# A change to a kernel

A Trainium2 kernel in raw Bass. Each change is traced through the code before it is run; then its result is given, and at the end why.

## The inputs

The reference program's inputs, by name, type and shape:

~~~text
x: float32 [12500, 32]
src: int32 [200000]
dst: int32 [200000]
edge_attr3_2x32: float32 [200000, 2, 32]
L0_gnn_W_l_in: float32 [64, 32]
L0_gnn_b_l_in: float32 [64]
L0_gnn_W_r_in: float32 [64, 32]
L0_gnn_W_l_out: float32 [32, 64]
L0_gnn_b_l_out: float32 [32]
L0_gnn_W_r_out: float32 [32, 64]
L1_gnn_W1: float32 [32, 32]
L1_gnn_b1: float32 [32]
L1_gnn_W2s: float32 [32, 64]
L1_gnn_b2s: float32 [64]
L1_gnn_W2d: float32 [32, 64]
L1_gnn_b2d: float32 [64]
L1_gnn_attn: float32 [1, 2, 32]
~~~

## The kernel

This version passes the check below. Parts that the changes do not touch are left out, as marked.

~~~python
import concourse.bass as bass
from concourse import mybir
from concourse.alu_op_type import AluOpType as ALU
from contextlib import ExitStack
F32 = mybir.dt.float32
I32 = mybir.dt.int32
BF16 = mybir.dt.bfloat16
F16 = mybir.dt.float16
ACT = mybir.ActivationFunctionType
AX = mybir.AxisListType
DVE_ENGINE = [mybir.EngineType.DVE]
SP_ENGINE = [mybir.EngineType.SP]
# ... lines 13 to 16 left out
WINDOW = 128
SLOTS = 4
SG = 2
ST = SG * K
IG = SLOTS * SG
F = 32
HID = 64
H = 2
ROW = HID + H
PART = 7
BEFORE = 3
# ... lines 28 to 39 left out
ALL_HIGHS = 100
BANK = 512
RING = 4
LEAD = 2
QUARTERS = 4
# ... lines 45 to 49 left out
    for span, tiles, per_block in CLASSES:
        yield span, slice(tile, tile + tiles), pieces_of(span)
        tile += tiles
def piece_range(pieces):
    own = [tiles for _, tiles, n in class_ranges() if n == pieces]
    return slice(own[0].start, own[-1].stop)
class Head:
    def __init__(self):
        self.blocks, self.units, self.items = [], [], []
        tile = 0
        for span, tiles, per_block in CLASSES:
            pieces = pieces_of(span)
            size = span * ALL_HIGHS // pieces
            for _ in range(tiles // per_block):
                block, first = len(self.blocks), len(self.units)
                step = 2 if pieces == 1 else 1
                assert per_block % step == 0 and per_block * span <= P
                for t in range(tile, tile + per_block, step):
                    item = len(self.items)
                    banks = [(item, i, (i * pieces + piece) * size) for i in range(step) for piece in range(pieces)]
                    self.items.append({"tiles": list(range(t, t + step)), "span": span, "first": len(self.units),
                                       "last": len(self.units) + len(banks) // 2 - 1})
                    for u in range(len(banks) // 2):
                        self.units.append({"banks": banks[2 * u:2 * u + 2], "block": block, "span": span,
                                           "column": (t - tile) * span, "size": size, "pieces": pieces,
                                           "highs": slice(2 * u * ALL_HIGHS // pieces, (2 * u + 2) * ALL_HIGHS // pieces)})
                self.blocks.append({"tile": tile, "tiles": per_block, "span": span, "columns": per_block * span,
                                    "first": first, "end": len(self.units)})
                tile += per_block
        self.first_blocks = sum(block["tile"] < FIRST_TILES for block in self.blocks)
class Plan:
    def __init__(self, head, read, blocks):
        self.read, self.blocks = read, head.blocks[:blocks]
        self.first_unit = head.blocks[read]["first"]
# ... lines 84 to 100 stand in the diff
                length = 4
# ... lines 102 to 111 stand in the diff
        self.add_at.setdefault(after + 2, []).append(b)
    def tiles(self, count):
        whole, at, adds, n, done = sum(self.weight), {}, {}, 0, 0
        for u, w in enumerate(self.weight):
            done += w
            while n < count * ST and done * (count * ST + 12) >= whole * (n + 12):
                at.setdefault(u, []).append(divmod(n, ST))
                if n % ST == ST - 1:
                    adds.setdefault(u + 1, []).append(n // ST)
                n += 1
        assert n == count * ST
        return at, adds
def sizes(n_nodes, n_edges):
    iters = -(-n_edges // (GROUP * IG))
    groups = iters * IG
    rows = groups // K
    chunks = -(-(n_nodes + WINDOW) // GROUP)
# ... lines 129 to 133 left out
class Link:
    def __init__(self, engine, sem):
        self.engine, self.sem, self.count, self.base = engine, sem, 0, 0
# ... lines 137 to 142 left out
    def after(self, total):
# ... lines 144 to 146 left out
def build(nc, x, src, dst, edge_attr, wl_in, bl_in, wr_in, wl_out, bl_out, wr_out,
          w1, b1, w2s, b2s, w2d, b2d, attn, out):
    N, E = x.shape[0], src.shape[0]
    IT, G, J, NCH = sizes(N, E)
    LONG = K * GROUP
    NK = NCH * K
# ... lines 153 to 165 left out
    with ExitStack() as whole:
        def sb(name, shape, dt=F32, ctx=whole):
            return ctx.enter_context(nc.sbuf_tensor(name, shape, dt))
# ... lines 169 to 174 left out
        def new_sem(ctx, name):
            sem = ctx.enter_context(nc.semaphore(name))
            spent.append(sem.num)
# ... lines 178 to 185 left out
        iota = sb("iota", [P, WINDOW])
# ... lines 187 to 205 left out
        head = Head()
# ... lines 207 to 210 left out
        COUNTS = NK * P
# ... lines 212 to 214 left out
        at = COUNTS
        head_key, at = scratch[:, at:at + HT], at + HT
        head_low, at = scratch[:, at:at + HT], at + HT
        count_up, at = scratch[:, at:at + WIDEST * NK // 2].bitcast(F16), at + WIDEST * NK // 2
        sums, at = scratch[:, at:at + 2 * F].rearrange("p (w f) -> p w f", w=2), at + 2 * F
        places, at = scratch[:, at:at + 2 * WINDOW].rearrange("p (w q) -> p w q", w=2), at + 2 * WINDOW
        lows, at = scratch[:, at:at + RING * P].bitcast(BF16).rearrange("p (i w q) -> p i w q", i=RING, w=2), at + RING * P
# ... lines 222 to 229 left out
        BIG_W = 2 * F + 2 * ROW
        w_big, add_big = (nodes[:, :, :, :].rearrange("p c k f -> p (c k f)")[:, i * BIG_W:(i + 1) * BIG_W]
                          for i in range(2))
        with ExitStack() as ctx:
# ... lines 234 to 254 left out
            steps = scratch[:, 3 * LONG:4 * LONG]
# ... lines 256 to 262 left out
            ps_s = ctx.enter_context(nc.psum_tensor("ps_starts", [P, 2, 512], F32))
# ... lines 264 to 315 left out
            def _(pool):
                pool.iota(iota_i[:, :], [[1, P]], base=0, channel_multiplier=0).then_inc(iotas, 1)
                pool.iota(pid_i[:, :], [[0, 1]], base=0, channel_multiplier=1).then_inc(iotas, 1)
# ... lines 319 to 324 left out
                pool.iota(count_i, [[1, WIDEST * NK]], base=0, channel_multiplier=0).then_inc(within_made, 1)
                pool.wait_ge(within_made, 3)
                for i, (span, _, per_block) in enumerate(CLASSES):
                    pool.iota(spread_i[:, i, 0:per_block * span].rearrange("p (t d) -> p t d", d=span),
                              [[1, per_block], [0, span]], base=0, channel_multiplier=-1).then_inc(within_made, 1)
                    pool.iota(within_i[:, i, 0:per_block * span].rearrange("a (t d) -> a t d", d=span),
                              [[0, per_block], [1, span]], base=0, channel_multiplier=0).then_inc(within_made, 1)
# ... lines 332 to 340 left out
            def _(sp):
# ... lines 342 to 345 left out
                for rows, values, landed, pads in loads:
# ... lines 347 to 349 left out
                    sp.dma_start(rows[FULLJ:FULLJ + 1, 0:RESTJ],
                                 values[FULLJ * LONG:E].rearrange("(j q) -> j q", q=RESTJ)).then_inc(landed, 16)
# ... lines 352 to 377 left out
            def _(act):
                tile, b = 0, 0
                act.wait_ge(pads_set, 3)
                for span, tiles, per_block in CLASSES:
                    blocks = tiles // per_block
# ... lines 383 to 407 left out
                act.activation(table_a[0:3 * F, 0:2 * CLASS_COLUMNS], nothing.to_broadcast([3 * F, 2 * CLASS_COLUMNS]),
                               ACT.Copy).then_inc(zeroed, 1)
# ... lines 410 to 429 left out
            def _(dve):
# ... lines 431 to 487 left out
                for span, tiles, per_block in CLASSES:
                    blocks = tiles // per_block
# ... lines 490 to 496 left out
                for span, tiles, per_block in CLASSES:
                    blocks = tiles // per_block
# ... lines 499 to 504 left out
                for pieces in (2, 4):
                    own = piece_range(pieces)
# ... lines 507 to 519 left out
                for pieces in (1, 2, 4):
                    own = piece_range(pieces)
# ... lines 522 to 541 left out
                for i, (span, tiles, per_block) in enumerate(CLASSES):
                    blocks = tiles // per_block
                    columns = head_rel[0:per_block * span, b:b + blocks]
# ... lines 545 to 627 left out
                pe.wait_ge(w_copied, 1)
                pe.matmul(ps_w[0:HID, 2, P - 1:P], w_in_t[3 * F:4 * F, :], b_out[3 * F:4 * F, 0:1], start=True, stop=True)\
                  .then_inc(bias_seen, 1)
                pe.wait_ge(bad_ready, 1)
                pe.transpose(ps_b[0:1, 0:P], worst[:, :], ident[:, :]).then_inc(bad_turned, 1)
        TURN, APART = 150, 32
        def segment_sum_pass(tag, table_dram, values, carry, plan, store):
            done = plan.blocks[-1]["tile"] + plan.blocks[-1]["tiles"]
            assert not store or TURN + APART * (NCH - 1) + 2 < plan.end_unit - plan.first_unit
# ... lines 637 to 643 stand in the diff
                counts = scratch[:, 0:COUNTS].bitcast(BF16).rearrange("p (w a q) -> p w a q", w=2, a=NK)
                ring = e_tab[:, :, :, :].rearrange("p g k h -> p (g k h)").bitcast(BF16)
                cells = ring[:, 0:RING * WIDEST * NK].rearrange("p (i q) -> p i q", i=RING)
                ps_c = [ctx.enter_context(nc.psum_tensor(f"{tag}_ps_c{i}", [P, 2, 512], F32)) for i in range(3)]
                ps_d = ctx.enter_context(nc.psum_tensor(f"{tag}_ps_d", [P, 512], F32))
                ps_s = ctx.enter_context(nc.psum_tensor(f"{tag}_ps_s", [P, 512], F32))
                sem = lambda n: new_sem(ctx, f"{tag}_{n}")
                gathered = by_slot[tag]
                def slot_sums(i, g):
# ... lines 653 to 660 stand in the diff
                        "summed_up", "windowed", "head_added", "onehot_ready", "summed", "tail_added", "turned", "placed",
                        "quarter_used", "distant", "lent_ready"))
# ... lines 663 to 669 stand in the diff
                    for i in range(EARLY if store else 0, slots):
                        s = i % SLOTS
                        if i >= SLOTS:
                            pool.wait_ge(summed, i - SLOTS + 1)
                        pool.sem_inc(opened, 1)
                        for t in range(ST):
                            g, k = (n0 + i) * SG + t // K, t % K
                            pool.indirect_dma_start(
                                out=gath[:, s, t, 0:F], out_offset=None, in_=table_dram,
                                in_offset=bass.IndirectOffsetOnAxis(ap=src_idx[:, g, k:k + 1], axis=0),
                            ).then_inc(gathered[s], 16)
                @block.sync
                def _(sp):
                    for b in range(len(plan.blocks) if store else 0):
                        sp.wait_ge(kept, kept_before(b))
                        sp.dma_start(count_dram[b, :, :], counts[:, b % 2, :, :].rearrange("p a q -> p (a q)"))\
                          .then_inc(stored[b % 2], 16)
                    if store:
# ... lines 688 to 701 stand in the diff
                        for part in range(3):
                            for h, rows in enumerate(halves):
                                if part:
# ... lines 705 to 711 stand in the diff
                            g, k = (n0 + i) * SG + t // K, t % K
                            far = act.activation(onehot[:, i % 2, t, :], iota[:, :], ACT.Square,
                                                 bias=dst_rel[:, g, k:k + 1], scale=-1.0)
                        far.then_inc(distant, 1)
# ... lines 716 to 730 stand in the diff
                                           .rearrange("f (p k) -> f k p", k=K),
# ... lines 732 to 764 stand in the diff
                            m.then_inc(counted, 1)
                        c, odd = divmod(step - TURN + 2, APART)
                        if store and 0 <= c < NCH and not odd:
                            if c:
                                pe.wait_ge(placed, c)
                            for k in range(K):
                                m = pe.matmul(ps_s[3 * F:4 * F, k * P:(k + 1) * P], values[:, c * K + k, :], ident[:, :],
# ... lines 772 to 801 stand in the diff
                                if i < lent:
                                    pe.wait_ge(lent_ready, i + 1)
                                else:
                                    pe.wait_ge(onehot_ready, i - lent + 1)
                                if i >= 2:
                                    pe.wait_ge(tail_added, (i - 1) * SG)
                                pe.wait_ge(gathered[i % SLOTS], (i // SLOTS + 1) * 16 * ST)
                            m = pe.matmul(slot_sums(i, t // K), gath[:, i % SLOTS, t, 0:F],
# ... lines 810 to 813 left out
                def _(dve):
                    def make_onehot(i):
                        if i >= 2:
                            dve.wait_ge(summed, i - 1)
                        dve.tensor_tensor(
                            onehot[:, i % 2, :, :], wide(iota[:, :], 1, [P, ST, WINDOW]),
                            wide(dst_rel[:, (n0 + i) * SG:(n0 + i + 1) * SG, :].rearrange("p g k -> p (g k)"), 2,
                                 [P, ST, WINDOW]), ALU.is_equal).then_inc(onehot_ready, 1)
                    def make_cells(n):
                        item = head.items[n]
                        if n - RING >= plan.first_item:
                            dve.wait_ge(counted, head.items[n - RING]["last"] + 1 - plan.first_unit)
                        first, both = item["tiles"][0], len(item["tiles"])
                        for i, tile in enumerate(item["tiles"]):
                            width = item["span"] * NK
                            d = dve.tensor_scalar(cells[:, n % RING, i * width:(i + 1) * width], count_up[:, 0:width],
                                                  head_key[:, tile:tile + 1], None, ALU.is_equal)
                        if both == 2:
                            d = dve.tensor_tensor(lows[:, n % RING, :, :], wide(count_up[:, 0:P], 1, [P, 2, P]),
                                                  wide(head_low[:, first:first + 2], 2, [P, 2, P]), ALU.is_equal)
                        else:
                            d = dve.tensor_scalar(lows[:, n % RING, 0, :], count_up[:, 0:P],
                                                  head_low[:, first:first + 1], None, ALU.is_equal)
                        d.then_inc(cells_made, 1)
                    if not read:
                        unused = scratch[:, 0:COUNTS].rearrange("p (c q) -> p c q", q=P // 2)
                        dve.memset(unused[:, :, 56:], 0.0).then_inc(padded, 1)
                    for part in range(0 if store else 2):
                        for h, rows in enumerate(halves):
                            dve.wait_ge(cut, part * len(halves) + h + 1)
                            dve.tensor_tensor(values[:, rows, :], values[:, rows, :],
                                              parts[:, rows, part * F:(part + 1) * F], ALU.subtract).then_inc(less, 1)
                    made, starts, heads_added, tails_added = plan.first_item, [], 0, 0
# ... lines 847 to 854 stand in the diff
                            dve.wait_ge(cut, step // 4 + 1)
                            part = step // 4
# ... lines 857 to 877 stand in the diff
                            dve.tensor_tensor(to, to, ps_s[2 * F:3 * F, 0:WINDOW], ALU.add).then_inc(head_added, 1)
                            heads_added += 1
                        for i, t in taken.get(step, ()):
                            if t == 0 and lent <= i + 1 < slots:
                                make_onehot(i + 1)
                        for i in adds.get(step, ()):
                            if i % SLOTS == 0:
                                last = min(G, (n0 + i + SLOTS) * SG)
# ... lines 886 to 889 left out
                            for g in range(SG):
                                if not store and tails_added:
                                    dve.wait_ge(tail_added, tails_added)
                                elif i >= 2 or g:
                                    dve.wait_ge(tail_added, i * SG + g if g else (i - 1) * SG)
                                if not store and heads_added:
                                    dve.wait_ge(head_added, heads_added)
                                to = table_a[place_of(i), bass.ds(starts[i % SLOTS * SG + g], WINDOW)]
                                dve.tensor_tensor(to, to, slot_sums(i, g), ALU.add).then_inc(tail_added, 1)
# ... lines 899 to 992 left out
        def general_scores():
            gathered = alone["scores"]
            with ExitStack() as ctx:
                near = sb("general_dst", [P, ST], F32, ctx)
                sem = lambda n: new_sem(ctx, f"ge_{n}")
                asked, dst_in, indices, opened, link_sem, scored, stored = map(sem, (
# ... lines 999 to 1001 left out
                def _(sp):
                    with only_if_general(sp):
# ... lines 1004 to 1007 left out
                        sp.dma_start(e_dram.rearrange("(g p k) h -> p g (k h)", p=P, k=K),
                                     general_e.rearrange("p g k h -> p g (k h)")).then_inc(stored, 16)
                        sp.wait_ge(stored, 16)
# ... lines 1011 to 1044 left out
        def general_softmax():
            with ExitStack() as ctx:
                number = sb("general_number", [P, 1], F32, ctx)
                first = sb("general_first", [P, 1], F32, ctx)
# ... lines 1049 to 1055 left out
                number_in, link_sem, stats_ready, stored, begun = map(
                    sem, ("number_in", "link", "stats_ready", "stored", "begun"))
# ... lines 1058 to 1061 left out
                def _(sp):
                    with only_if_general(sp):
# ... lines 1064 to 1072 left out
                        sp.dma_start(nd_dram.rearrange("(b p) c -> p b c", p=P), stats[:, :, :]).then_inc(stored, 16)
                        sp.wait_ge(stored, 16)
# ... lines 1075 to 1083 left out
                def _(pool):
                    with only_if_general(pool):
                        pool.iota(idx_buf[:, 0, 0:1], [[0, 1]], base=0, channel_multiplier=1).then_inc(number_in, 1)
                @block.vector
                def _(dve):
                    link = Link(dve, link_sem)
                    with only_if_general(dve):
# ... lines 1091 to 1094 left out
                        for which, s in enumerate(passes):
                            with dve.Fori(0, J) as q:
                                dve.tensor_copy(number[:, :], first[:, :]).then_inc(s["asked"], 1)
# ... lines 1098 to 1100 left out
                                with dve.Fori(0, NB) as b:
# ... lines 1102 to 1107 left out
                                    sums = stats[:, bass.ds(b, 1), H:2 * H].rearrange("p b h -> p (b h)")
# ... lines 1109 to 1112 left out
                                    op, kept = (ALU.add, sums) if which else (ALU.max, tops)
                                    done(dve, dve.tensor_reduce(found[:, :], val, AX.X, op), s["found"], step)
                                    done(dve, dve.tensor_tensor(kept, kept, found[:, :], op), s["kept"], step)
                                    done(dve, dve.tensor_scalar(number[:, :], number[:, :], float(P), None, ALU.add),
                                         s["stepped"], step)
                        sums = stats[:, :, H:2 * H]
# ... lines 1119 to 1121 left out
        def messages():
            gathered = alone["messages"]
            def fill(ctx, asked):
                near = sb("general_near", [P, ST], F32, ctx)
                exps = sb("general_exps", [P, ST, H], F32, ctx)
                weight = sb("general_weight", [P, ST, H], F32, ctx)
                sem = lambda n: new_sem(ctx, f"gm_{n}")
                near_in, indices, opened, filled, r_in, link_sem, less, exp_done, centred, msg_exp = map(sem, (
# ... lines 1130 to 1134 left out
                def on_sync(sp, n, left):
                    sp.dma_start(near[:, :], dcol_dram[:, bass.ds(n * ST, ST)]).then_inc(near_in, 16)
                    for g in range(SG):
                        parts = min(P, max(0, left - g * GROUP) // K)
# ... lines 1139 to 1153 left out
                def on_scalar(act, n):
                    act.wait_ge(less, n + 1)
# ... lines 1156 to 1158 left out
                def on_vector(dve, n):
# ... lines 1160 to 1173 left out
                    dve.tensor_scalar(exps[:, :, :], exps[:, :, :], 0.0, None, ALU.min).then_inc(less, 1)
# ... lines 1175 to 1179 left out
                    dve.tensor_tensor(heads(en), heads(en), over(weight[:, :, :]), ALU.mult).then_inc(centred, 1)
# ... lines 1181 to 1183 left out
                    dve.tensor_tensor(heads(en), heads(en), over(weight[:, :, :]), ALU.mult).then_inc(filled, 1)
# ... lines 1185 to 1189 left out
        parts = sb("parts", [P, NK, 3 * F], BF16, early)
        segment_sum_pass("sum_x", x, flat_nodes, flat_rest, Plan(head, 0, head.first_blocks), True)
        general_sum("all_x", F, table_a, E, gathering("all_x", x, F), 3 * F)
        with ExitStack() as ctx:
            at, y_sb = 0, flat_rest
            columns, at = scratch[0:F + 1, at:at + BIG_W], at + BIG_W
# ... lines 1196 to 1274 left out
            def _(dve):
# ... lines 1276 to 1292 left out
                dve.tensor_copy(columns[F:F + 1, F:2 * F], w_node[F:F + 1, 2 * ROW:2 * ROW + F]).then_inc(rows_made, 1)
                dve.tensor_reduce(row_mean[:, 1:2], w1_twice[:, :], AX.X, ALU.add)
                dve.wait_ge(rows_made, 1)
                dve.tensor_reduce(row_mean[0:F + 1, 0:1], columns[:, F:2 * F], AX.X, ALU.add).then_inc(means_summed, 1)
# ... lines 1297 to 1305 left out
                dve.tensor_copy(columns[:, 2 * F:], w_node[:, 0:2 * ROW]).then_inc(columns_made, 1)
# ... lines 1307 to 1328 left out
            def _(sp):
# ... lines 1330 to 1336 left out
                sp.wait_ge(last_stored, head.first_blocks // 2 * 16)
# ... lines 1338 to 1341 left out
        with ExitStack() as ctx:
            BUFS = 4
# ... lines 1344 to 1348 left out
            (pads_set, rows_loaded, places_made, places_stored, projected, squared, var_ready, sqrt_done, rec_done,
             taken) = map(sem, ("pads_set", "rows_loaded", "places_made", "places_stored", "projected", "squared",
                                "var_ready", "sqrt_done", "rec_done", "taken"))
            stored = [sem(f"stored{i}") for i in range(BUFS)]
# ... lines 1353 to 1359 left out
            def _(pe):
                for c in range(NCH):
                    if c >= 4:
                        pe.wait_ge(taken, c - 3)
# ... lines 1364 to 1382 left out
            def _(dve):
                def finish(c):
# ... lines 1385 to 1387 left out
                    if c >= BUFS:
                        dve.wait_ge(stored[c % BUFS], c // BUFS * 32)
# ... lines 1390 to 1397 left out
                    t.then_inc(taken, 1)
# ... lines 1399 to 1406 left out
            def _(pool):
# ... lines 1408 to 1416 left out
                for c in range(K):
                    pool.tensor_scalar(placed[:, c * GROUP:(c + 1) * GROUP].rearrange("j (k p) -> j k p", k=K),
                                       dst_rows[:, c * GROUP:(c + 1) * GROUP].rearrange("j (p k) -> j k p", k=K),
                                       float(2 * WINDOW), -1.0, ALU.min, ALU.max).then_inc(places_made, 1)
# ... lines 1421 to 1425 left out
            def _(sp):
# ... lines 1427 to 1429 left out
                for c in range(NCH):
# ... lines 1431 to 1435 left out
                    sp.wait_ge(taken, c + 1)
                    for which, table in enumerate((fs_dram, fd_dram)):
                        sp.dma_start(table[c * GROUP:(c + 1) * GROUP, :].rearrange("(p k) f -> p (k f)", k=K),
                                     fsd[:, c % BUFS, which, :, :].rearrange("p k f -> p (k f)")).then_inc(stored[c % BUFS], 16)
                sp.wait_ge(places_stored, 32)
                for i in range(BUFS):
                    sp.wait_ge(stored[i], (NCH + BUFS - 1 - i) // BUFS * 32)
# ... lines 1443 to 1445 left out
        with ExitStack() as ctx:
            def take(at, *shape):
                size = 1
# ... lines 1449 to 1474 left out
            weight = sb("weight", [P, SLOTS, ST * H], F32, ctx)
            bias = sb("bias", [P, SLOTS, ST * H], F32, ctx)
            total = sb("total", [P, SLOTS, ST * H], F32, ctx)
            ends = sb("ends", [P, 4], F32, ctx)
# ... lines 1479 to 1487 left out
            ps_s = ctx.enter_context(nc.psum_tensor("ps_s", [P, K, P], F32))
            ps_r = ctx.enter_context(nc.psum_tensor("ps_r", [P, 512], F32))
            def sem(n):
                return new_sem(ctx, f"e_{n}")
# ... lines 1492 to 1502 left out
            loaded = [sem(f"loaded{s}") for s in range(SLOTS)]
            (multiplied, top_ready, bias_ready, exp_done, sum_ready, rec_ready, msg_ready, oh_msg_ready, summed,
             added) = map(sem, ("multiplied", "top_ready", "bias_ready", "exp_done", "sum_ready", "rec_ready",
# ... lines 1506 to 1509 left out
            def walk(engine, before, step, lag=LAG):
# ... lines 1511 to 1513 left out
                while it < IT:
# ... lines 1515 to 1522 left out
                    end = it
# ... lines 1524 to 1548 left out
            def after(n, least):
# ... lines 1550 to 1555 left out
            def _(sp):
                AHEAD = LAG - 1
                starts = []
                def load_dst(part):
                    first = part * PART * IG * GROUP
# ... lines 1561 to 1576 left out
                def step(m, n, s, piece):
# ... lines 1578 to 1583 left out
                    if exists(n, 0):
# ... lines 1585 to 1591 left out
                        for g in range(SG):
                            parts = P
                            if isinstance(n, int):
                                parts = min(P, max(0, E - (n * SG + g) * GROUP) // K)
# ... lines 1596 to 1714 left out
            def _(act):
                def make_onehot(to, n):
                    places = dst_rel[:, bass.ds(n * SG, SG), :].rearrange("p g k -> p (g k)")
# ... lines 1718 to 1749 left out
            def _(dve):
# ... lines 1751 to 1758 left out
                def before(it, messages=True):
# ... lines 1760 to 1765 left out
                    if isinstance(n, int):
# ... lines 1767 to 1772 left out
                        first = n * SG
                    else:
                        base[0] = None
                        first = (n - 3) * SG
# ... lines 1777 to 1779 left out
                def step(m, n, s, piece):
# ... lines 1781 to 1800 left out
                    if m is not None:
                        if after(m, 1):
                            dve.wait_ge(scored, m)
                        for g in range(SG):
                            dve.wait_ge(spread[g], m + 1)
                            parts = lrelu[:, g * K:(g + 1) * K, :].rearrange("p t (h f) -> p t h f", h=H)
# ... lines 1807 to 1812 left out
                    if m is not None:
                        dve.wait_ge(masked, (m + 1) * (SG * H))
                        dve.wait_ge(spread_used[SG - 1], m + 1)
                        to = e_tab[:, bass.ds(m * SG + BEFORE, SG), :, :].rearrange("p g k h -> p (g k h)")
# ... lines 1817 to 1820 left out
                    if exists(n, 1):
                        first = K if m is not None else 0
# ... lines 1823 to 1825 left out
                    if exists(n, 3):
                        dve.wait_ge(summed, n - 2)
                        for g in range(SG):
# ... lines 1829 to 1832 left out
                            to = table_a[0:HID, bass.ds(starts[j], WINDOW)]
# ... lines 1834 to 2062 left out
def kernel(**inputs):
# ... lines 2064 to 2068 left out
    for name in _INS:
        a = np.ascontiguousarray(inputs[name])
        arrays[f"in_{name}"] = a
        args.append(nc.dram_tensor(f"in_{name}", a.shape, mybir.dt.from_np(a.dtype), kind="ExternalInput").ap())
# ... lines 2073 to 2075 left out
~~~

## The check

Each version is built for the chip and then run in the instruction-level simulator with its race detector on. The run must end, and the outputs must be finite and agree with the reference within bounds. A version can fail by a data race, a semaphore race, a deadlock, NaN or inf, wrong values, a read of memory that it has not written, or a refusal by the build. The simulator fills memory that was never written with NaN and refuses most reads of bytes that still belong to an earlier tile.

## Change 1, to the kernel above

~~~diff
--- before.py
+++ after.py
@@ -84,17 +84,23 @@
         self.first_item = head.units[self.first_unit]["banks"][0][0]
         self.end_unit = head.blocks[blocks - 1]["end"]
         self.end_item = head.units[self.end_unit - 1]["banks"][1][0] + 1
-        self.products, self.parts_at, self.window_at, self.add_at, self.unit_at = {}, {}, {}, {}, {}
-        self.weight = [2350.0] * (QUARTERS * read)
-        for b in range(read):
-            for i in range(QUARTERS):
-                self.products.setdefault(b * QUARTERS + i, []).append((b, i, QUARTERS))
-            self.ends(b, (b + 1) * QUARTERS)
-        for u in range(self.first_unit, self.end_unit):
-            self.unit_at[len(self.weight)] = u
-            self.weight.append(2 * (head.units[u]["size"] / 2.4 + 20.0))
-        for b in range(read, blocks):
-            after = QUARTERS * read + head.blocks[b]["end"] - self.first_unit
+        self.order, self.products, self.parts_at, self.window_at, self.add_at, self.units_at = [], {}, {}, {}, {}, {}
+        if read:
+            self.mixed(head, blocks)
+        else:
+            self.counted(head, blocks)
+        self.place = {b: j for j, b in enumerate(self.order)}
+        self.steps = len(self.weight) + 8
+        self.made_by, units = [], 0
+        for step in range(self.steps + LEAD):
+            units += len(self.units_at.get(step, ()))
+            self.made_by.append(units)
+    def counted(self, head, blocks):
+        self.order = list(range(blocks))
+        self.weight = [self.cost(head, u) for u in range(self.end_unit)]
+        self.units_at = {u: [u] for u in range(self.end_unit)}
+        for b in range(blocks):
+            after = head.blocks[b]["end"]
             if b + 1 < blocks:
                 length = head.blocks[b + 1]["end"] - head.blocks[b]["end"] - 2
             else:
@@ -102,10 +108,37 @@
             for i in range(length):
                 self.products.setdefault(after + i, []).append((b, i, length))
             self.ends(b, after + length + 1)
-        for step in range(QUARTERS * read, len(self.weight)):
+        for step in range(len(self.weight)):
             for _, _, length in self.products.get(step, ()):
                 self.weight[step] += 66.0 * ALL_HIGHS / length
-        self.steps = len(self.weight) + 8
+    def mixed(self, head, blocks):
+        own = blocks - self.read
+        self.weight = [66.0 * ALL_HIGHS / QUARTERS] * (QUARTERS * self.read) + [0.0]
+        begin, c = 0, 0
+        for r in range(self.read + 1):
+            step = r * QUARTERS
+            if c < own and (c + 1) * self.read <= r * own:
+                b = self.read + c
+                first, end = head.blocks[b]["first"], head.blocks[b]["end"]
+                for u in range(first, end):
+                    at = begin + (u - first) * (step - 1 - begin) // (end - first)
+                    self.units_at.setdefault(at, []).append(u)
+                    self.weight[at] += self.cost(head, u)
+                self.products.setdefault(step, []).append((b, 0, 1))
+                self.weight[step] += 66.0 * ALL_HIGHS
+                self.order.append(b)
+                self.ends(b, step + 1)
+                begin, c = step, c + 1
+            if r < self.read:
+                for i in range(QUARTERS):
+                    self.products.setdefault(step + i, []).append((r, i, QUARTERS))
+                self.order.append(r)
+                self.ends(r, step + QUARTERS)
+        assert c == own and max(len(units) for units in self.units_at.values()) <= 2
+    def cost(self, head, u):
+        return 2 * (head.units[u]["size"] / 2.4 + 20.0)
+    def buffer(self, b):
+        return b % 2 if not self.read else int(b >= self.read)
     def ends(self, b, after):
         self.parts_at.setdefault(after, []).append(b)
         self.window_at.setdefault(after + 1, []).append(b)
@@ -637,7 +670,7 @@
             n0, slots = done // ST, IT * SLOTS - done // ST
             taken, adds = plan.tiles(slots)
             read = plan.read
-            lent = sum(1 for step in range(QUARTERS * read) for i, t in taken.get(step, ()) if t == 0)
+            lent = slots if read else 0
             def kept_before(b):
                 return head.blocks[b]["end"] - plan.first_unit
             with ExitStack() as ctx:
@@ -653,8 +686,8 @@
                     return ps_s[i % 2 * F:(i % 2 + 1) * F, g * WINDOW:(g + 1) * WINDOW]
                 def place_of(i):
                     return slice(i % 2 * F, (i % 2 + 1) * F) if store else slice(2 * F, 3 * F)
-                def product_of(b):
-                    return ps_c[1][:, 1, 0:3 * F] if b < read and b % 2 else ps_d[:, 0:3 * F]
+                def product_of(j):
+                    return ps_d[:, j % 2 * 3 * F:(j % 2 + 1) * 3 * F]
                 opened, padded, cells_made, counted, kept, cut, less, multiplied, summed_up, windowed, \
                     head_added, onehot_ready, summed, tail_added, turned, placed, quarter_used, distant, lent_ready = map(sem, (
                         "opened", "padded", "cells_made", "counted", "kept", "cut", "less", "multiplied",
@@ -663,7 +696,7 @@
                 stored = [sem("stored0"), last_stored]
                 halves = [slice(i * NK // 2, (i + 1) * NK // 2) for i in range(2)]
                 cuts = 3 if store else 3 * len(halves)
-                loaded = [sem(f"loaded{q}") for q in range(2 * QUARTERS)]
+                loaded = [sem(f"loaded{q}") for q in range(QUARTERS)]
                 block = ctx.enter_context(nc.Block())
                 @block.gpsimd
                 def _(pool):
@@ -688,14 +721,14 @@
                         sp.wait_ge(stored[0], (len(plan.blocks) + 1) // 2 * 16)
                     for b in range(read):
                         for i in range(QUARTERS):
-                            if b >= 2 and i == QUARTERS - 1:
-                                sp.wait_ge(multiplied, b - 1)
-                            elif b >= 2:
-                                sp.wait_ge(quarter_used, (b - 2) * (QUARTERS - 1) + i + 1)
+                            if b and i == QUARTERS - 1:
+                                sp.wait_ge(multiplied, plan.place[b - 1] + 1)
+                            elif b:
+                                sp.wait_ge(quarter_used, (b - 1) * (QUARTERS - 1) + i + 1)
                             rows = slice(NK * i // QUARTERS, NK * (i + 1) // QUARTERS)
-                            sp.dma_start(counts[:, b % 2, rows, :].rearrange("p a q -> p (a q)"),
+                            sp.dma_start(counts[:, 0, rows, :].rearrange("p a q -> p (a q)"),
                                          count_dram[b, :, rows.start * P:rows.stop * P])\
-                              .then_inc(loaded[b % 2 * QUARTERS + i], 16)
+                              .then_inc(loaded[i], 16)
                 @block.scalar
                 def _(act):
                     if not store:
@@ -705,7 +738,7 @@
                                     act.wait_ge(less, (part - 1) * len(halves) + h + 1)
                                 act.activation(parts[:, rows, part * F:(part + 1) * F], values[:, rows, :], ACT.Copy)\
                                    .then_inc(cut, 1)
-                    for i in range(lent):
+                    def lend_onehot(i):
                         if i >= 2:
                             act.wait_ge(summed, i - 1)
                         for t in range(ST):
@@ -716,15 +749,36 @@
                         act.wait_ge(distant, i + 1)
                         act.activation(onehot[:, i % 2, :, :], onehot[:, i % 2, :, :], ACT.Relu,
                                        bias=unit_col[:, 0:1], scale=-2.0).then_inc(lent_ready, 1)
+                    def keep(u):
+                        unit = head.units[plan.first_unit + u]
+                        b, q, d = unit["block"], unit["size"], unit["span"]
+                        w = plan.buffer(b)
+                        if read and b > read:
+                            act.wait_ge(multiplied, plan.place[b - 1] + 1)
+                        elif not read and b >= 2:
+                            act.wait_ge(multiplied, b - 1)
+                            act.wait_ge(stored[w], b // 2 * 16)
+                        elif not read:
+                            act.wait_ge(padded, 1)
+                        act.wait_ge(counted, u + 1)
+                        if unit["pieces"] == 1:
+                            to = counts[:, w, :, unit["column"]:unit["column"] + 2 * d]\
+                                .rearrange("p a (h d) -> p h a d", h=2)
+                        else:
+                            to = counts[:, w, unit["highs"], unit["column"]:unit["column"] + d]\
+                                .rearrange("p (h a) d -> p h a d", h=2)
+                        act.activation(to, ps_c[u % 3][:, :, 0:q].rearrange("p h (d a) -> p h a d", d=d),
+                                       ACT.Copy).then_inc(kept, 1)
                     if store:
                         act.activation(parts[:, :, 0:F], values, ACT.Copy).then_inc(cut, 1)
-                    for u, unit in enumerate(head.units[plan.first_unit:plan.end_unit]):
-                        b, q, d = unit["block"], unit["size"], unit["span"]
-                        if store and u in (4, 8):
-                            act.wait_ge(less, u // 4)
-                            part = u // 4
+                    for i in range(min(lent, 1)):
+                        lend_onehot(i)
+                    for step in range(plan.steps):
+                        if store and step in (4, 8):
+                            act.wait_ge(less, step // 4)
+                            part = step // 4
                             act.activation(parts[:, :, part * F:(part + 1) * F], carry, ACT.Copy).then_inc(cut, 1)
-                        c, odd = divmod(u - TURN, APART)
+                        c, odd = divmod(step - TURN, APART)
                         if store and 0 <= c < NCH and not odd:
                             act.wait_ge(turned, c + 1)
                             act.activation(table_a[3 * F:4 * F, c * GROUP:(c + 1) * GROUP]
@@ -732,33 +786,20 @@
                                            ps_s[3 * F:4 * F, :].rearrange("f (k p) -> f k p", k=K), ACT.Identity,
                                            bias=b_out[3 * F:4 * F, 0:1])\
                                .then_inc(placed, 1)
-                        if b >= 2:
-                            act.wait_ge(multiplied, b - 1)
-                            if store:
-                                act.wait_ge(stored[b % 2], b // 2 * 16)
-                        else:
-                            act.wait_ge(padded, 1)
-                        act.wait_ge(counted, u + 1)
-                        if unit["pieces"] == 1:
-                            to = counts[:, b % 2, :, unit["column"]:unit["column"] + 2 * d]\
-                                .rearrange("p a (h d) -> p h a d", h=2)
-                        else:
-                            to = counts[:, b % 2, unit["highs"], unit["column"]:unit["column"] + d]\
-                                .rearrange("p (h a) d -> p h a d", h=2)
-                        act.activation(to, ps_c[u % 3][:, :, 0:q].rearrange("p h (d a) -> p h a d", d=d),
-                                       ACT.Copy).then_inc(kept, 1)
+                        for u in plan.units_at.get(step, ()):
+                            keep(u - plan.first_unit)
+                        for i, t in taken.get(step, ()):
+                            if t == 0 and i + 1 < lent:
+                                lend_onehot(i + 1)
                 @block.tensor
                 def _(pe):
                     for step in range(plan.steps):
-                        if step in plan.unit_at:
-                            unit = head.units[plan.unit_at[step]]
-                            u = plan.unit_at[step] - plan.first_unit
+                        for at in plan.units_at.get(step, ()):
+                            unit, u = head.units[at], at - plan.first_unit
                             q = unit["size"]
                             pe.wait_ge(cells_made, unit["banks"][1][0] + 1 - plan.first_item)
                             if u >= 3:
                                 pe.wait_ge(kept, u - 2)
-                            elif read and u == 1:
-                                pe.wait_ge(summed_up, read // 2 * 2)
                             for h, (item, i, at) in enumerate(unit["banks"]):
                                 m = pe.matmul(ps_c[u % 3][:, h, 0:q], lows[:, item % RING, i, :],
                                               cells[:, item % RING, at:at + q], start=True, stop=True)
@@ -772,30 +813,29 @@
                                               start=True, stop=True)
                             m.then_inc(turned, 1)
                         for b, i, length in plan.products.get(step, ()):
+                            j = plan.place[b]
                             if i == 0:
                                 if b >= read:
                                     pe.wait_ge(kept, kept_before(b))
-                                if i == 0 and b == 0:
+                                if j == 0:
                                     pe.wait_ge(cut, cuts)
-                                if b > read:
-                                    pe.wait_ge(summed_up, b)
-                                elif b >= 2:
-                                    pe.wait_ge(summed_up, b - 1)
+                                if j >= 2:
+                                    pe.wait_ge(summed_up, j - 1)
                             if b < read:
-                                pe.wait_ge(loaded[b % 2 * QUARTERS + i], b // 2 * 16 + 16)
+                                pe.wait_ge(loaded[i], b * 16 + 16)
                             for a in range(NK * i // length, NK * (i + 1) // length):
-                                m = pe.matmul(product_of(b), counts[:, b % 2, a, :], parts[:, a, :],
+                                m = pe.matmul(product_of(j), counts[:, plan.buffer(b), a, :], parts[:, a, :],
                                               start=(a == 0), stop=(a == NK - 1))
                             if i == length - 1:
                                 m.then_inc(multiplied, 1)
                             elif b < read:
                                 m.then_inc(quarter_used, 1)
                         for b in plan.window_at.get(step, ()):
-                            columns = head.blocks[b]["columns"]
-                            pe.wait_ge(summed_up, b + 1)
-                            if b >= 1:
-                                pe.wait_ge(head_added, b)
-                            pe.matmul(ps_s[2 * F:3 * F, 0:WINDOW], sums[0:columns, b % 2, :], places[0:columns, b % 2, :],
+                            columns, j = head.blocks[b]["columns"], plan.place[b]
+                            pe.wait_ge(summed_up, j + 1)
+                            if j >= 1:
+                                pe.wait_ge(head_added, j)
+                            pe.matmul(ps_s[2 * F:3 * F, 0:WINDOW], sums[0:columns, j % 2, :], places[0:columns, j % 2, :],
                                       start=True, stop=True).then_inc(windowed, 1)
                         for i, t in taken.get(step, ()):
                             if t == 0:
@@ -847,8 +887,8 @@
                     if not lent:
                         make_onehot(0)
                     for step in range(plan.steps):
-                        while made < plan.end_item and head.items[made]["first"] <= (
-                                step + LEAD - read * QUARTERS + plan.first_unit):
+                        while made < plan.end_item and head.items[made]["first"] < (
+                                plan.first_unit + plan.made_by[step + LEAD]):
                             make_cells(made)
                             made += 1
                         if store and step in (1, 5):
@@ -857,21 +897,22 @@
                             dve.tensor_tensor(carry, values if part == 0 else carry,
                                               parts[:, :, part * F:(part + 1) * F], ALU.subtract).then_inc(less, 1)
                         for b in plan.parts_at.get(step, ()):
-                            dve.wait_ge(multiplied, b + 1)
-                            if b >= 2:
-                                dve.wait_ge(windowed, b - 1)
+                            j = plan.place[b]
+                            dve.wait_ge(multiplied, j + 1)
+                            if j >= 2:
+                                dve.wait_ge(windowed, j - 1)
                             columns = head.blocks[b]["columns"]
-                            dve.tensor_scalar(places[0:columns, b % 2, :], iota[0:columns, :],
+                            dve.tensor_scalar(places[0:columns, j % 2, :], iota[0:columns, :],
                                               head_rel[0:columns, b:b + 1], None, ALU.is_equal)
-                            dve.tensor_reduce(sums[0:columns, b % 2, :], product_of(b)[0:columns, :]
+                            dve.tensor_reduce(sums[0:columns, j % 2, :], product_of(j)[0:columns, :]
                                               .rearrange("p (w f) -> p f w", w=3), AX.X, ALU.add).then_inc(summed_up, 1)
                         for b in plan.add_at.get(step, ()):
                             first = nc.values_load_multi_w_load_instructions(
                                 head_win[0:1, b:b + 1], engines=DVE_ENGINE, min_val=0, max_val=N,
                                 skip_runtime_bounds_check_because=CLAMPED)[1][0]
-                            dve.wait_ge(windowed, b + 1)
-                            if b:
-                                dve.wait_ge(head_added, b)
+                            dve.wait_ge(windowed, plan.place[b] + 1)
+                            if plan.place[b]:
+                                dve.wait_ge(head_added, plan.place[b])
                             if not store and tails_added:
                                 dve.wait_ge(tail_added, tails_added)
                             to = table_a[2 * F:3 * F, bass.ds(first, WINDOW)]
~~~

### Trace

1. Hunks in order.
- `Plan.__init__` and `counted`: new `order`, `units_at`, `place`, `made_by`. `read == 0` goes to `counted`.
- `mixed`, `cost`, `buffer`: own blocks are interleaved with read blocks. The `counts` half is `b % 2` for the store pass, 0 for read blocks, 1 for own blocks.
- `lent = slots if read else 0`: touches `onehot`, `distant`, `lent_ready`.
- `product_of(j)`: now columns of `ps_d` only.
- `loaded`: 4 semaphores instead of 8.
- Sync loads: all go to `counts[:, 0]`, with new waits on `multiplied` and `quarter_used`.
- Scalar: `lend_onehot` and `keep` become functions and the loop runs over steps.
- Tensor: units by step, two `summed_up` waits removed, products and windows indexed by `j`.
- Vector: `made_by` paces `make_cells`. `sums`, `places` and waits are indexed by `j`.

2. Shape and bank of `product_of`. With F = 32, `3 * F` = 96. Even `j` gives `ps_d[:, 0:96]`, odd `j` gives `ps_d[:, 96:192]`. `ps_d` is `[P, 512]` F32, 2048 bytes per partition. The Trainium skill, "PSUM — Partial Sum Buffer", gives a bank as 2 KiB, so both products lie in one bank on the same partitions. Both ranges are in bounds. No tensor is added to PSUM or SBUF.

3. What kept writer and reader apart before. The old `product_of(b)` put odd read blocks in `ps_c[1][:, 1, 0:3 * F]`, another bank, and only there was the looser wait `pe.wait_ge(summed_up, b - 1)` used. For `b > read`, where consecutive blocks shared `ps_d`, the wait was `pe.wait_ge(summed_up, b)`: block b started only after the reduce of block b - 1 had finished. The change removes that line. Every block now gets `if j >= 2: pe.wait_ge(summed_up, j - 1)`.

4. Store pass, `Plan(head, 0, head.first_blocks)`, where `j = b`. Let `end[b]` be the block's end unit. Products of b run at steps `end[b]` to `end[b + 1] - 3`, since `length = end[b + 1] - end[b] - 2`. `ends(b, after + length + 1)` sets `parts_at` to `end[b + 1] - 1`, `window_at` to `end[b + 1]` and `add_at` to `end[b + 1] + 1`. Products of b + 1 begin at step `end[b + 1]`.

5. Can the first product matmuls of block 1 overlap the reduce of block 0? In the tensor loop the `plan.products` loop comes before the `plan.window_at` loop. At step `end[1]`, `i == 0`, `j = 1`, the only wait is `pe.wait_ge(kept, kept_before(1))`, a scalar count. `j >= 2` is false, so there is no `summed_up` wait. The matmuls write `ps_d[:, 96:192]`. The wait `pe.wait_ge(summed_up, j + 1)` for the window of block 0 comes after them in the stream. The vector engine's `tensor_reduce(sums[...], product_of(j)[0:columns, :]...)` for j = 0 reads `ps_d[0:columns, 0:96]` after `dve.wait_ge(multiplied, 1)` and nothing that places it against block 1's matmuls.

6. Is there an indirect order? The reduce sits at vector step `end[1] - 1`. The cells made before it cover items whose first unit is below `made_by[step + 2]` = `end[1] + 2`. The tensor engine at step `end[1]` waits `cells_made` for unit `end[1]`, made at vector step `end[1] - 2` or earlier, so ahead of the reduce. The waits on the vector engine in the `taken` loop at tensor step `end[1] - 1` are `onehot_ready` of `i + 1`, made at the step where slot `i - 1` began, and `tail_added` of `(i - 1) * SG`, raised the step after slot `i - 2` ended. Both come from vector steps at or before `end[1] - 1`. A tie at that very step needs slot `i - 1` to pass wholly inside one step, which a slot of ST tiles spread by weight does not give at every block. In `keep`, `kept` waits on `counted`, `padded`, and for b ≥ 2 `multiplied` and `stored`, none of which follows the reduce. The two accesses stay unordered.

7. Middle and last trips. For j = 2: `summed_up >= 1` covers the reduce of block 0 in columns 0:96, which it overwrites, so no byte is shared without order. The reduce of block 1 in columns 96:192 may still run. The last block has `length = 4` and starts at its own `end`, one step after `parts_at` of the block before, the same picture. The PSUM page cited above states that two engines on the same bank and quadrant at once raise `PSUM_COLLISION` even at disjoint columns, and that guarding goes by bank and quadrant, not by address. The matmul output `ps_d[:, ...]` covers all 128 partitions, so it shares quadrant 0 with any `0:columns` read. This is a PSUM bank conflict at each block boundary.

8. Accumulation bits. `start=(a == 0)` for block j + 1 clears the bits of the whole bank. Block j's group has ended by then: the Trainium skill, "TensorE: Matmul & The Clock Gate", has matmuls start and end in program order. In `mixed`, an own block's single product `(b, 0, 1)` is appended at `step` before `(r, 0, QUARTERS)`, and read block r - 1 ended at `step - 1`. No two groups are open together, and clearing bits leaves data readable.

9. Second pass, same bank. Read block r + 1 starts at step 4(r + 1), which is `parts_at` of r. Its wait is `summed_up >= j - 1`, so the reduce of `j - 1` again runs beside writes into `ps_d`. The `Plan` call of this pass is among the lines left out.

10. Loads into `counts[:, 0]`. Each read block raises `quarter_used` three times. For b = 1, i = 0 the wait is `0 * 3 + 0 + 1` = 1, quarter 0 of block 0 used; i = 2 waits 3. For i = 3 it waits `multiplied >= place[0] + 1`, and `multiplied` rises in `order`, so that names block 0. One transfer per `loaded[i]` is in flight, and `b * 16 + 16` counts it exactly.

11. `counts[:, 1]` in `keep`. For `b > read`, `multiplied >= place[b - 1] + 1` protects the overwrite. Its units start at `begin`, the step of that product. On the tensor engine these units precede the product in the step, and with two units at most, `kept >= u - 2` refers only to units of the earlier block, so no cycle forms. For `b == read` the old `padded` wait goes; the memset exists only under `if not read`. Padding of half 1 comes from the first pass, ordered by block boundaries.

12. The removed `elif read and u == 1: pe.wait_ge(summed_up, read // 2 * 2)` guarded the borrowed `ps_c[1]` bank, which products no longer use. It goes with its cause.

13. `lend_onehot(i + 1)` is issued at the step where slot i begins and waits `summed >= i`, slot i - 1, the earlier reader of that half. Slot i - 1 needs `lent_ready >= i`, raised earlier in the scalar stream. With `lent = slots` the vector test `lent <= i + 1 < slots` never holds, so one engine writes `onehot`.

14. Weighing. Steps 8 and 10 to 13 close. Steps 5 to 7 and 9 show a tensor write and a vector read of the bank of `ps_d` with no order, first at block 1 of the store pass and again in the second pass. It does not depend on data, and it precedes any fault of the later pass. The bytes are disjoint, so the outcome rests on the detector treating the bank as the unit. The forecast is a data race by PSUM bank conflict.

Verdict before the run: it fails with a data race (chance of passing: 12 in 100).

### Result

The version failed with a data race.

~~~text
PsumBankConflict: PSUM bank conflict (core 0): PE WRITE(sum_x_ps_d) and the earlier DVE READ(sum_x_ps_d) both use PSUM bank 6, partitions 0-31, and nothing orders them: the earlier instruction is DVE instruction #315 and engine PE is only synchronized with DVE instructions through #310.
Prior Instruction I-18117 : DVE TensorReduce out=[dt.float32@scratch_set+15598:[[16432, 128], [1, 32]]] in=[dt.float32@sum_x_ps_d_set:[[512, 128], [1, 32], [32, 3]]] op=AluOpType.add axis=AxisListType.X  update:S[sum_x_summed_up]++1
Current Instruction I-7094 :  PE Matmult wait:S[sum_x_kept]>=53 out=[dt.float32@sum_x_ps_d_set+96:[[512, 128], [1, 96]]] in=[dt.bfloat16@parts_set:[[9600, 128], [1, 96]], dt.bfloat16@scratch_set+12800:[[32864, 128], [1, 128]]] start_tensor_calc=True stop_tensor_calc=False tile_size=(128, 128) tile_position=(0, 0) 
~~~

## Trying a fix

Steps 5 to 7 found this: PE writes `ps_d` at +96 for block 1, waiting only `sum_x_kept` >= 53, while DVE #315 reduces block 0 and PE knows DVE through #310. Each product needs the preceding reduce; in `mixed`, a read block must not require it one vector step ahead.

~~~diff
--- before.py
+++ after.py
@@ -132,5 +132,5 @@
             if r < self.read:
                 for i in range(QUARTERS):
-                    self.products.setdefault(step + i, []).append((r, i, QUARTERS))
+                    self.products.setdefault(step + max(i, 1), []).append((r, i, QUARTERS))
                 self.order.append(r)
                 self.ends(r, step + QUARTERS)
@@ -820,6 +820,6 @@
                                 if j == 0:
                                     pe.wait_ge(cut, cuts)
-                                if j >= 2:
-                                    pe.wait_ge(summed_up, j - 1)
+                                if j:
+                                    pe.wait_ge(summed_up, j)
                             if b < read:
                                 pe.wait_ge(loaded[i], b * 16 + 16)
~~~

`summed_up >= j` puts every product after the previous reduce, in both passes. In `mixed`, the own block is reduced at vector step 4r + 1, whose cells may need units counted at that same tensor step; moving quarter 0 there lets those units run first. Product order, counts and space stay unchanged. The remaining risk is a hidden deadlock between dense units and short slots, or a fault in left-out lines; passing is more likely than not. Chance of passing: 77 in 100.

The patched version passed the check.

The run confirms that waiting for the reduce of `j - 1` closes the reported conflict, that neither pass then shows one, and that the version completes; it was not run on a chip. The patch cures the fault. It gives up the overlap of a product with the preceding reduce, which was the use of the two column halves. The move of quarter 0, made for every read block, was not tested alone. The deadlock it targets rests on unit density, set by left-out lines.

## Why change 1 failed

`pe.wait_ge(summed_up, j - 1)` covers the reduce of `j - 2`, not that of `j - 1`, whose half lies in the same bank. At block 1, where the message falls, `if j >= 2` leaves out even that wait. In the original kernel `if b > read: pe.wait_ge(summed_up, b)` ordered this pair.

The rule, in the message and in the Trainium skill, "PSUM — Partial Sum Buffer", alike: two engines on one bank and quadrant need an order, even at disjoint columns. By that page a chip raises `PSUM_COLLISION` and colliding reads mostly get wrong data when the accesses overlap in time (not run).

The trace in hindsight. Step 5 decided it, with the bank rule of step 7; the message settles step 14's doubt: the bank is the unit.

Step 3, "only there was the looser wait": the old `elif b >= 2` applied it to every `b` from 2 to `read`, even blocks in `ps_d` included.

Step 6, "wholly inside one step": for `tail_added` two steps suffice, as slot `i - 2` may end one step before slot `i` begins.

Step 11, "the old `padded` wait goes": the old code waited on `padded` only for `b < 2`. With `read` of 2 or more, `b == read` took the `b >= 2` branch, so the wait that goes is `act.wait_ge(multiplied, b - 1)`. It is not missed, as read blocks now use half 0 alone.

The same fault in the second pass, step 9, was not reached by the failing run; the patched version lacks it, as each product there also waits for the reduce before it. Steps 9 and 11 rested on left-out lines, step 6's slot pacing on a guess.

To carry over. When a change double-buffers a PSUM result by columns or loosens a wait from `j` to `j - 1`, check whether both halves lie in one bank and quadrant. If they do, the next matmul must wait for the other engine's read of the previous half.
